# A change to a kernel

A Trainium2 kernel in Tile. Each change is traced through the code before it is run; then its result is given, and at the end why.

## The inputs

From the reference program:

~~~python
kernel_name = 'mk_prb_d4_jaxref_r8_f3f353'
~~~

The reference program's inputs, by name, type and shape:

~~~text
L0_attn_x: float32 [4, 256, 512]
L0_attn_wq: float32 [512, 512]
L0_attn_wk: float32 [512, 512]
L0_attn_wv: float32 [512, 512]
L0_attn_wo: float32 [512, 512]
L0_ffn_gate_qweight: int32 [64, 1376]
L0_ffn_gate_scales: float16 [4, 1376]
L0_ffn_gate_zeros: int32 [4, 172]
L0_ffn_up_qweight: int32 [64, 1376]
L0_ffn_up_scales: float16 [4, 1376]
L0_ffn_up_zeros: int32 [4, 172]
L0_ffn_down_qweight: int32 [172, 512]
L0_ffn_down_scales: float16 [11, 512]
L0_ffn_down_zeros: int32 [11, 64]
L1_attn_bv_q: float32 [4, 128]
L1_attn_bv_k: float32 [4, 128]
L1_attn_bv_v: float32 [4, 128]
L1_ffn_W: float32 [512, 512]
L1_ffn_b: float32 [512]
L1_ffn_A: float32 [64, 512]
L1_ffn_B: float32 [512, 64]
L1_ffn_gate_w: float32 [4, 512]
L1_ffn_gate_b: float32 [4]
L2_attn_Wqkv: float32 [6144, 512]
L2_attn_Wo: float32 [512, 4096]
L2_ffn_W_base: float32 [512, 512]
L2_ffn_b_base: float32 [512]
L2_ffn_A_w: float32 [16, 512]
L2_ffn_B_w: float32 [512, 16]
L2_ffn_router_w: float32 [8, 512]
L2_ffn_cores: float32 [8, 16, 16]
L3_attn_Wq: float32 [4096, 512]
L3_attn_bq: float32 [4096]
L3_attn_Wk: float32 [1024, 512]
L3_attn_bk: float32 [1024]
L3_attn_Wv: float32 [1024, 512]
L3_attn_bv: float32 [1024]
L3_attn_Wo: float32 [512, 4096]
L3_attn_M: float32 [8, 128, 128]
L3_attn_z: float32 [8, 128]
L3_ffn_weight_packed: int32 [131072]
L3_ffn_scale: float32 [512, 1]
L3_ffn_zero_point: float32 [512, 1]
L3_ffn_bias: float32 [512]
~~~

## The kernel

This version passes the check below. Parts that the changes do not touch are left out, as marked.

~~~python
from contextlib import ExitStack, contextmanager
import numpy as np
import concourse.bass as bass
import concourse.tile as tile
from concourse import mybir
from concourse.masks import make_identity, make_causal_mask
from concourse._compat import with_exitstack
F32 = mybir.dt.float32
F16 = mybir.dt.float16
I32 = mybir.dt.int32
F32R = mybir.dt.float32r
AF = mybir.ActivationFunctionType
ALU = mybir.AluOpType
AX = mybir.AxisListType
PSUM = bass.MemoryType.PSUM
P = 128
B, T, C = 4, 256, 512
NT = B * T // P
NC = C // P
NEG = -1e30
# ... lines 21 to 30 stand in the diff
RANK, EXPERTS = 16, 8
L3_HEADS, L3_G = 8, 4
ME = P + 1
@with_exitstack
def block_stack(ctx: ExitStack, tc: tile.TileContext, d: dict, out: bass.AP):
    nc = tc.nc
    const = ctx.enter_context(tc.tile_pool(name="const", bufs=1))
    small = ctx.enter_context(tc.tile_pool(name="small", bufs=4))
    lnp = ctx.enter_context(tc.tile_pool(name="lnp", bufs=2))
    banks = {}
    @contextmanager
    def psum_banks(name, **tags):
        with tc.tile_pool(name=name, bufs=1, space=PSUM) as pool:
            banks.update(pool=pool, tags=tags)
            yield
    def ps(tag, shape, name):
        return banks["pool"].tile(shape, F32, tag=tag, name=name, bufs=banks["tags"][tag])
    def bc(ap, axis, n):
        v = ap.unsqueeze(axis)
        shape = list(v.shape)
        shape[axis] = n
        return v.to_broadcast(shape)
    def add_bias(name, pool):
        row = pool.tile([P, C], F32, name=name + "_row")
        nc.gpsimd.dma_start(out=row, in_=bc(d[name], 0, P))
        for t in range(NT):
            nc.gpsimd.tensor_tensor(x_sb[:, t, :], x_sb[:, t, :], row, ALU.add)
    def load(pool, name, dtype=F32, eng=None):
        src = d[name]
        t = pool.tile(list(src.shape), dtype, tag=name, name=name + "_sb")
        (eng or nc.sync).dma_start(out=t, in_=src)
        return t
    def evac(i, dst, src):
        if i % 2:
            nc.scalar.copy(dst, src)
        else:
            nc.vector.tensor_copy(dst, src)
    def halves(pool, src, shape, name):
        hi = pool.tile(shape, F32R, tag="hi", name=name + "_hi")
        lo = pool.tile(shape, F32R, tag="lo", name=name + "_lo")
        nc.scalar.copy(hi, src)
        nc.vector.tensor_tensor(lo, src, hi.bitcast(F32), ALU.subtract)
        return hi, lo
    x_sb = const.tile([P, NT, C], F32, name="x_sb")
    def load_x(t):
        eng = nc.sync if t % 2 == 0 else nc.scalar
        eng.dma_start(out=x_sb[:, t, :], in_=d["x"][t * P : (t + 1) * P, :])
    for t in range(2):
        load_x(t)
    xT = const.tile([P, NC, B * T], F32, name="xT")
# ... lines 81 to 98 left out
    def normed(t, moments, patterns):
        xn = lnp.tile([P, C], F32, tag="xn", name=f"xn_{t}")
        dst, src = xn, x_sb[:, t, :]
        if patterns:
            before, after, sizes = patterns
            dst = xn.rearrange(after, **sizes)
            src = src.rearrange(before, **sizes)
# ... lines 106 to 112 left out
    def norm(patterns=None, keep=None):
# ... lines 114 to 121 left out
    def softmax(smp, s0, s1):
        p0 = smp.tile([P, 2, P], F32, tag="p0", name="p0")
        p1 = smp.tile([P, 2, 2 * P], F32, tag="p1", name="p1")
        nc.vector.tensor_tensor(p0, s0, bc(cmask[:, P : 2 * P], 1, 2), ALU.add)
        nc.vector.tensor_tensor(p1, s1, bc(cmask, 1, 2), ALU.add)
        return normalised(p0, p1)
    def normalised(p0, p1):
        nm = small.tile([P, 4], F32, tag="nm", name="nm")
        sums = small.tile([P, 4], F32, tag="sums", name="sums")
        nc.vector.tensor_reduce(nm[:, 0:2], p0, AX.X, ALU.max, negate=True)
        nc.vector.tensor_reduce(nm[:, 2:4], p1, AX.X, ALU.max, negate=True)
        for i in range(4):
            p = (p0 if i < 2 else p1)[:, i % 2, :]
            nc.scalar.activation(
                p, p, AF.Exp, bias=nm[:, i : i + 1], scale=1.0, accum_out=sums[:, i : i + 1]
            )
        rs = small.tile([P, 4], F32, tag="rs", name="rs")
        nc.vector.reciprocal(rs, sums)
        nc.gpsimd.tensor_tensor(p0, p0, bc(rs[:, 0:2], 2, P), ALU.mult)
        nc.gpsimd.tensor_tensor(p1, p1, bc(rs[:, 2:4], 2, 2 * P), ALU.mult)
        return p0, p1
    def transposed(smp, p0, p1):
        t0 = ps("T", [P, 2, 2 * P], "pT0")
# ... lines 145 to 148 left out
        nc.scalar.copy(q0, t0)
        t1 = ps("T", [P, 2, P], "pT1")
# ... lines 151 to 155 left out
    def layer0_attention(hook, aside):
        with (
            tc.tile_pool(name="a0w", bufs=1) as wp,
            tc.tile_pool(name="a0", bufs=2) as ap,
            tc.tile_pool(name="a0s", bufs=8) as smp,
            psum_banks("ps_a0", A=4, T=2, H=2),
        ):
            wq, wk = (wp.tile([P, NC, C], F32, name=n + "_sb") for n in ("wq", "wk"))
            first, second = slice(0, C // 2), slice(C // 2, C)
            nc.sync.dma_start(out=wq[:, :, first], in_=d["wq"][:, :, first])
            nc.scalar.dma_start(out=wk[:, :, first], in_=d["wk"][:, :, first])
            rope = load(wp, "rope0")
            swap = load(wp, "swap0", eng=nc.scalar)
            eo = load(wp, "eo0", eng=nc.scalar)
            for t in range(2, NT):
                load_x(t)
            nc.sync.dma_start(out=wq[:, :, second], in_=d["wq"][:, :, second])
            nc.scalar.dma_start(out=wk[:, :, second], in_=d["wk"][:, :, second])
            wv, wo = load(wp, "wv"), load(wp, "wo")
            vbuf = []
            for i in range(2):
                v = wp.tile([P, 2, 2, L0_PAIRS, 32], F32, name=f"v0_{i}")
# ... lines 178 to 184 stand in the diff
            mom = moments(range(2, NT))
            halves = [ps("H", [P, 2, T], f"half_{i}") for i in range(2)]
            halves = [x[:, i, :] for x in halves for i in range(2)]
            turns = []
            def hb():
                turns.append(0)
                return halves[len(turns) * 2 % 4 + len(turns) // 2 % 2]
            due = {}
            def at(h, *fs):
                due.setdefault(h, []).extend(fs)
            def turn(h, b):
                for k, t in enumerate((2 * b, 2 * b + 1)):
                    had = {}
                    def half(c0, t=t, had=had):
                        tp = had[c0] = hb().rearrange("p (c i) -> p c i", c=2)
                        for c in range(2):
                            f = slice((c0 + c) * P, (c0 + c + 1) * P)
                            nc.tensor.transpose(tp[:, c, :], had["xn"][:, f], ident)
                    def copy(c0, t=t, had=had):
                        evac(c0 // 2, xT[:, c0 : c0 + 2, t * P : (t + 1) * P], had[c0])
                    at(h, lambda t=t, had=had: had.update(xn=normed(t, mom, patterns)))
                    for c0 in (0, 2):
                        at(h + 2 + 2 * k, lambda c0=c0, f=half: f(c0))
                        at(h + 3 + 2 * k, lambda c0=c0, f=copy: f(c0))
            class Batch:
                def __init__(self, b):
                    self.b, self.cols = b, slice(b * T, (b + 1) * T)
                    self.qT = ap.tile([P, NC, T], F32, tag="qT", name=f"qT_{b}")
                    self.kT = ap.tile([P, NC, 2, T], F32, tag="kT", name=f"kT_{b}")
                    self.oT = ap.tile([P, NC, T], F32, tag="oT", name=f"oT_{b}")
                    self.v = vbuf[b % 2]
                def features(self, h, qk, blk):
                    had = {}
                    name = f"{self.b}_{qk}_{blk}"
                    def product():
                        pq = had["pq"] = hb()
                        for c in range(NC):
                            nc.tensor.matmul(
                                pq,
                                lhsT=(wq, wk)[qk][:, c, blk * P : (blk + 1) * P],
                                rhs=xT[:, c, self.cols],
                                start=c == 0,
                                stop=c == NC - 1,
                            )
                    def rotary():
                        for k, n in ((1, "qs"), (0, "qc")):
                            had[n] = ap.tile([P, T], F32, tag=n, name=n + name, bufs=3)
                            nc.vector.tensor_tensor(had[n], had["pq"], rope[:, 2 * qk + k, :], ALU.mult)
                    def rotate():
                        had["rot"] = hb()
                        nc.tensor.matmul(had["rot"], lhsT=swap, rhs=had["qs"], start=True, stop=True)
                    def add():
                        if qk == 0:
                            dst = self.qT[:, blk, :]
                        else:
                            dst = had["kk"] = ap.tile([P, T], F32, tag="kk", name="kk" + name)
                        nc.vector.tensor_tensor(dst, had["rot"], had["qc"], ALU.add)
                    def split():
                        dst, kk = self.kT[:, blk], had["kk"]
                        nc.scalar.activation(dst[:, 0, :], kk, AF.Copy, scale=eo[:, 0:1])
                        nc.vector.tensor_scalar(dst[:, 1, :], kk, eo[:, 1:2], None, ALU.mult)
# ... lines 246 to 251 left out
                def values(self, h, tt, half):
                    had = {}
                    def product():
                        pv = had["pv"] = hb()
                        t = 2 * self.b + tt
                        for c in range(NC):
                            nc.tensor.matmul(
                                pv,
                                lhsT=xT[:, c, t * P : (t + 1) * P],
                                rhs=wv[:, c, half * (C // 2) : (half + 1) * (C // 2)],
                                start=c == 0,
                                stop=c == NC - 1,
                            )
# ... lines 265 to 271 left out
                def output(self, h, tt, half):
                    had = {}
                    f = slice(half * (C // 2), (half + 1) * (C // 2))
                    def product():
                        po = had["po"] = hb()
                        for c in range(NC):
                            nc.tensor.matmul(
                                po,
                                lhsT=self.oT[:, c, tt * P : (tt + 1) * P],
                                rhs=wo[:, c, f],
                                start=c == 0,
                                stop=c == NC - 1,
                            )
                    def add():
                        xs = x_sb[:, 2 * self.b + tt, f]
                        nc.vector.tensor_tensor(xs, xs, had["po"], ALU.add)
                    at(h, product)
                    at(h + 1, add)
            rows = [slice(32 * i, 32 * i + 32) for i in range(4)]
            class Block:
                def __init__(self, u, blk):
                    self.u, self.blk = u, blk
                    self.p, self.keys = [], []
# ... lines 295 to 297 left out
                    self.s = [ps("A", [P, 2, n], f"s{part}_{self.blk}_{i}") for i in range(4)]
# ... lines 299 to 306 left out
                def masked(self, part, i):
# ... lines 308 to 313 left out
                                smp.tile([P, 2, 2], F32, tag="sums", name="sums"),
# ... lines 315 to 317 left out
                    p1, p0, nm, _, _ = self.p[i]
                    for e in range(2):
                        nc.vector.tensor_tensor_reduce(
# ... lines 321 to 323 left out
                            scale=-1.0,
# ... lines 325 to 329 left out
                def exponentials(self, e, i):
                    p1, p0, nm, sums, _ = self.p[i]
                    for part, p in ((1, p1), (0, p0)):
                        nc.scalar.activation(
# ... lines 334 to 337 left out
                            scale=-1.0,
                            accum_out=sums[:, e, part : part + 1],
                        )
                def normalise(self, e, i):
                    p1, p0, _, sums, rs = self.p[i]
# ... lines 343 to 350 left out
                def transpose(self, e, i):
                    p1, p0 = self.p[i][:2]
                    tp = ps("T", [P, 3, P], "pT")
                    for k, src in enumerate((p0[:, e, :], p1[:, e, 0:P], p1[:, e, P:T])):
                        nc.tensor.transpose(tp[:, k, :], src, ident)
                    self.turned = tp
                def copied(self, e, i):
                    self.keys.append(smp.tile([P, 3, P], F32, tag="keys", name="keys"))
# ... lines 359 to 372 left out
                def gathered(self, e, av):
                    dst = self.u.oT[:, self.blk, :]
# ... lines 375 to 391 left out
            for h in range(-20, -4):
                for f in due.pop(h, ()):
                    f()
            blocks = []
            E = mybir.EngineType
            with tc.manual_schedule(engines={E.PE, E.DVE, E.Activation, E.Pool}):
                def start(part, n):
                    if part:
                        blocks.append(Block(batches[n // NC], n % NC))
                    blocks[n].scores(part)
                for part in (1, 0):
                    start(part, 0)
                    for i in range(4):
                        blocks[0].masked(part, i)
                for h in range(end + 20):
                    n, s = divmod(h, 8)
                    b, k = divmod(h, span)
                    if k == 2 and b + 1 < B:
                        turn(h, b + 1)
                        batches.append(Batch(b + 1))
# ... lines 412 to 419 left out
                    if k == 17 and 1 <= b < B or h == end:
                        for i in range(4):
                            batches[b - 1].output(h + (2 if h < end else 1) * i, i // 2, i % 2)
                    part = int(s < 4)
                    if s % 4 == 0 and n + 1 < N:
                        start(part, n + 1)
                    if s % 4 == 0 and 8 <= h < len(heads) + 8:
                        m, e, _ = heads[h - 8]
                        av = blocks[m].values(e)
                        at(h + 1, lambda m=m, e=e, av=av: blocks[m].gathered(e, av))
                    if h < len(heads):
                        blocks[n].exponentials(*heads[h][1:])
                    if 1 <= h <= len(heads):
                        m, e, i = heads[h - 1]
                        blocks[m].normalise(e, i)
                    if n + 1 < N:
                        blocks[n + 1].masked(part, s % 4)
                    if 4 <= h < len(heads) + 4:
                        m, e, i = heads[h - 4]
                        blocks[m].copied(e, i)
                    if 3 <= h < len(heads) + 3:
                        m, e, i = heads[h - 3]
# ... lines 442 to 448 stand in the diff
        q = pool.tile(shape, I32, tag="nib", name=name)
        nc.vector.tensor_scalar(
# ... lines 451 to 586 stand in the diff
                        rhs=wd[:, k, :],
# ... lines 588 to 596 stand in the diff
        nc.vector.tensor_scalar(hard, hard, 2.0, -1.0, ALU.mult, ALU.add)
        nc.vector.tensor_tensor(hard, hard, mean.to_broadcast(shape), ALU.mult)
        nc.vector.tensor_tensor(hard, hard, w, ALU.subtract)
        nc.vector.tensor_tensor(hard, hard, w, ALU.add)
        return hard
    def layer1(w):
        with (
            tc.tile_pool(name="l1", bufs=1) as lp,
            tc.tile_pool(name="l1s", bufs=2) as sp,
            psum_banks("ps_l1s", A=2, V=2, M=2, T=2),
        ):
            H = L1_HEADS
            full = lp.tile([P, P], F32, name="full")
            nc.gpsimd.memset(full, 1.0)
            mag = lp.tile([P, 2, H], F32, name="mag")
            nc.scalar.activation(mag, w["bqk"], AF.Abs)
            pm = ps("M", [P, 2, H], "alpha")
            nc.tensor.matmul(pm, lhsT=full, rhs=mag, start=True, stop=True)
            alpha = lp.tile([P, 2, H], F32, name="alpha_qk")
            nc.vector.tensor_scalar(alpha, pm, 1.0 / P, None, ALU.mult)
            qk = signs(lp, w["bqk"], alpha, [P, 2, H], "qk")
            bind = lp.tile([P, H], F32, name="bind")
            nc.vector.tensor_tensor(bind, qk[:, 0, :], qk[:, 1, :], ALU.mult)
            alpha_v = lp.tile([P, H, 1], F32, name="alpha_v")
            nc.vector.tensor_reduce(
                alpha_v[:, :, 0], w["bv"], AX.X, ALU.add, apply_absolute_value=True
            )
            nc.vector.tensor_scalar(alpha_v, alpha_v, 1.0 / P, None, ALU.mult)
            vbind = signs(lp, w["bv"], alpha_v, [P, H, P], "v")
            vbind = vbind.rearrange("p h d -> p (h d)")
            val = lp.tile([P, NT, C], F32, name="val")
            norm(
                keep=lambda t, xn: nc.gpsimd.tensor_tensor(val[:, t, :], xn, vbind, ALU.mult),
            )
            qry = lp.tile([P, H, B * T], F32, name="qry")
            for half in range(2):
                cols = slice(half * 512, half * 512 + 512)
                for h in range(H):
                    nc.vector.tensor_scalar(
                        qry[:, h, cols], xT[:, h, cols], bind[:, h : h + 1], None, ALU.mult
                    )
            lowT = lp.tile([MAX_R + 1, B * T], F32, name="lowT")
            nc.gpsimd.memset(lowT[MAX_R : MAX_R + 1, :], 1.0)
            for g in range(NT // 4):
                n = MAX_R + 4
                pr = ps("M", [P, 4, n], f"rank_{g}")
                for i in range(4):
                    t = 4 * g + i
                    for c in range(NC):
                        nc.tensor.matmul(
                            pr[:, i, :],
                            lhsT=xT[:, c, t * P : (t + 1) * P],
                            rhs=w["rank"][:, c, :],
                            start=c == 0,
                            stop=c == NC - 1,
# ... lines 652 to 671 left out
                tp = ps("T", [MAX_R, 4, P], f"lowT_{g}")
# ... lines 673 to 679 left out
                s0 = ps("A", [P, 2, 2 * P], f"l1s0_{b}_{hp}")
                s1 = ps("A", [P, 2, P], f"l1s1_{b}_{hp}")
# ... lines 682 to 713 left out
            def outputs(b, att):
                for tt in range(2):
                    t = 2 * b + tt
                    cols = slice(t * P, (t + 1) * P)
                    po = ps("V", [P, C], f"l1o_{t}")
                    for c in range(NC):
                        nc.tensor.matmul(
                            po, lhsT=xT[:, c, cols], rhs=w["w1"][:, c, :], start=c == 0, stop=False
# ... lines 722 to 750 left out
    def layer2(w):
        with (
            tc.tile_pool(name="l2", bufs=1) as lp,
            tc.tile_pool(name="l2w", bufs=2) as wp,
            tc.tile_pool(name="l2a", bufs=3) as ap,
            tc.tile_pool(name="l2s", bufs=3) as smp,
            psum_banks("ps_l2s", A=2, V=2, M=2, T=2),
        ):
# ... lines 759 to 769 left out
            pr = ps("M", [P, NT, n], "route")
# ... lines 771 to 788 left out
            for g in range(NT // 4):
                tp = ps("T", [P, 4, P], f"zT_{g}")
# ... lines 791 to 797 left out
                nc.scalar.activation(
# ... lines 799 to 801 left out
                    scale=32.0 / 16.0,
                )
            pc = ps("M", [P, C], "core_out")
# ... lines 805 to 807 left out
            def project(g, b):
                wqkv, _ = ahead[g]
                cols = slice(b * T, (b + 1) * T)
                qT = ap.tile([P, L2_QH, T], F32, tag="q2", name=f"q2_{g}_{b}")
                kv = ap.tile([P, 2, T], F32, tag="kv2", name=f"kv2_{g}_{b}", bufs=2)
                def rotate(dst, src, tab):
                    shape = list(src.shape)
# ... lines 815 to 822 left out
                    pq = ps("M", [P, 2, T], f"pq2_{g}_{b}_{hp}")
# ... lines 824 to 834 left out
                pk = ps("M", [P, 2, T], f"pkv2_{g}_{b}")
# ... lines 836 to 857 left out
            def scores(u, hp):
                qT, kv, _ = u
                s0 = ps("A", [P, 2, P], "l2s0")
                s1 = ps("A", [P, 2, 2 * P], "l2s1")
# ... lines 862 to 872 left out
            def values(g, b, u, hp, p):
                _, kv, oT = u
                q0, q1 = transposed(smp, *p)
                av = ps("V", [P, 2, T], "av2")
# ... lines 877 to 883 left out
                _, wo = ahead[g]
                for tt in range(2):
                    t = 2 * b + tt
                    cols = slice(t * P, (t + 1) * P)
                    po = ps("M", [P, C], f"po2_{g}_{t}")
                    if g == 0:
                        for c in range(NC):
                            nc.tensor.matmul(
                                po, lhsT=xT[:, c, cols], rhs=w["w2"][:, c, :], start=c == 0, stop=False
# ... lines 893 to 915 left out
    def layer3_weights(pool):
# ... lines 917 to 919 left out
        for h in range(L3_HEADS):
            raw = pool.tile([P, L3_G, C], F32, tag="raw", name=f"raw_{h}")
# ... lines 922 to 928 left out
    def layer3(w):
        with (
            tc.tile_pool(name="l3", bufs=1) as lp,
            tc.tile_pool(name="l3s", bufs=2) as sp,
            psum_banks("ps_l3s", A=2, V=2, M=2, T=2),
        ):
            scale = lp.tile([P, C], F32, name="scale3")
# ... lines 936 to 952 left out
            for t in range(NT):
                hi, lo = halves(sp, xT[:, :, t * P : (t + 1) * P], [P, NC, P], f"x3_{t}")
                po = ps("V", [P, C], f"w3_{t}")
# ... lines 956 to 968 left out
            for half in range(2):
                cols = slice(half * 512, half * 512 + 512)
                sig = sp.tile([P, L3_HEADS, 512], F32, tag="sig", name=f"sig_{half}")
                for h in range(L3_HEADS):
                    pq = ps("M", [P, 512], f"q3_{half}_{h}")
# ... lines 974 to 981 left out
                    q = sp.tile([P, 512], F32, tag="q3", name=f"qb_{half}_{h}")
                    e = sp.tile([P, 512], F32, tag="e3", name=f"e_{half}_{h}")
# ... lines 984 to 986 left out
                    nc.vector.scalar_tensor_tensor(sig[:, h, :], q, 0.0, e, ALU.max, ALU.add)
                for i in range(4):
                    t = 4 * half + i
                    at = slice(i * P, (i + 1) * P)
                    ret = sp.tile([P, L3_HEADS, P], F32, tag="ret", name=f"ret_{t}")
                    for h0 in range(0, L3_HEADS, 3):
                        n = min(3, L3_HEADS - h0)
                        pn = ps("A", [P, n, ME], f"num_{t}_{h0}")
                        for k in range(n):
                            nc.tensor.matmul(
                                pn[:, k, :],
                                lhsT=sig[:, h0 + k, at],
# ... lines 999 to 1002 left out
                        den = small.tile([P, n], F32, tag="den", name=f"den_{t}_{h0}")
                        nc.vector.tensor_scalar(den, pn[:, :, P], 1e-6, None, ALU.add)
                        nc.vector.reciprocal(den, den)
                        nc.vector.tensor_tensor(
                            ret[:, h0 : h0 + n, :], pn[:, :, 0:P], bc(den, 2, P), ALU.mult
                        )
                    retT = sp.tile([P, L3_HEADS, P], F32, tag="retT", name=f"retT_{t}")
                    for g in range(2):
                        tp = ps("T", [P, 4, P], f"retT_{t}_{g}")
# ... lines 1012 to 1014 left out
                    po = ps("V", [P, C], f"o3_{t}")
                    for h in range(L3_HEADS):
                        nc.tensor.matmul(
                            po,
# ... lines 1019 to 1022 left out
                        )
                    nc.vector.tensor_tensor(x_sb[:, t, :], x_sb[:, t, :], po, ALU.add)
                    store(t)
    def store(t):
        nc.sync.dma_start(out=out[t * P : (t + 1) * P, :], in_=x_sb[:, t, :])
    def layer1_weights(pool):
        w = {n: load(pool, n) for n in ("w1", "rank", "bqk")}
        w["b1"] = pool.tile([MAX_R + 1, C], F32, name="b1")
        nc.sync.dma_start(out=w["b1"][0:MAX_R, :], in_=d["b1_rank"])
        nc.sync.dma_start(out=w["b1"][MAX_R : MAX_R + 1, :], in_=d["b1_bias"])
        w["gate_b"] = pool.tile([P, 4], F32, name="gate_b")
        nc.gpsimd.dma_start(out=w["gate_b"], in_=bc(d["gate_b"], 0, P))
        w["bv"] = pool.tile([P, L1_HEADS, P], F32, name="bv")
        nc.gpsimd.dma_start(out=w["bv"], in_=bc(d["bv"], 0, P))
# ... lines 1037 to 1055 stand in the diff
            layer1(w1)
        w_last = layer3_weights(w3p)
        layer2(w2)
        layer3(w_last)
def _rope(n, half):
    inv = (1.0 / 10000.0 ** (np.arange(half, dtype=np.float32) / np.float32(half))).astype(np.float32)
    ang = np.outer(inv, np.arange(n, dtype=np.float32)).astype(np.float32)
    return np.cos(ang), np.sin(ang)
def _constants():
    c, s = _rope(T, 8)
    c, s = np.tile(c, (16, 1)), np.tile(s, (16, 1))
    rope0 = np.stack([0.25 * c, 0.25 * s, c, s], 1).astype(np.float32)
    swap0 = np.zeros((P, P), np.float32)
    for m in range(P):
        if m % 16 < 8:
            swap0[m + 8, m] = -1.0
        else:
            swap0[m - 8, m] = 1.0
    even = (np.arange(P) % 32 < 16).astype(np.float32)
    c, s = _rope(T, 64)
    c, s = np.tile(c, (2, 1)), np.concatenate([s, -s])
    k = np.float32(1.0) / np.sqrt(np.float32(P))
    return {
# ... lines 1079 to 1084 stand in the diff
    if order is not None:
# ... lines 1086 to 1109 stand in the diff
    a["rank"] = _chunked(np.concatenate([i["L1_ffn_A"], i["L1_ffn_gate_w"]]).T)
    a["b1_rank"] = i["L1_ffn_B"].T
    a["b1_bias"] = i["L1_ffn_b"][None]
    a["gate_b"] = i["L1_ffn_gate_b"]
    a["bqk"] = np.stack([i["L1_attn_bv_q"].T, i["L1_attn_bv_k"].T], 1)
    a["bv"] = i["L1_attn_bv_v"]
    wqkv = i["L2_attn_Wqkv"].T
    nq, nkv = L2_GROUPS * L2_QH * P, L2_GROUPS * P
    parts = [
        wqkv[:, :nq].reshape(C, L2_GROUPS, -1),
        wqkv[:, nq : nq + nkv].reshape(C, L2_GROUPS, -1),
        wqkv[:, nq + nkv :].reshape(C, L2_GROUPS, -1),
    ]
    wqkv = np.concatenate(parts, -1).reshape(NC, P, L2_GROUPS, 6 * P)
    a["wqkv"] = wqkv.transpose(2, 1, 0, 3)
    a["wo2"] = i["L2_attn_Wo"].T.reshape(L2_GROUPS, L2_QH, P, C).transpose(0, 2, 1, 3)
    a["w2"] = _chunked(i["L2_ffn_W_base"].T)
    a["ar"] = _chunked(np.concatenate([i["L2_ffn_A_w"], i["L2_ffn_router_w"]]).T)
    a["cores"] = i["L2_ffn_cores"].reshape(EXPERTS * RANK, RANK).T
    a["bw"] = i["L2_ffn_B_w"].T
    a["b2"] = i["L2_ffn_b_base"]
    m, k, q = np.meshgrid(np.arange(2), np.arange(2), np.arange(P), indexing="ij")
    order3 = (2 * P * m + 2 * q + k).reshape(NC, P)
    wq3 = i["L3_attn_Wq"].reshape(L3_HEADS, L3_G, P, C)[:, 0].reshape(L3_HEADS * P, C)
    a["wq3"] = _chunked(wq3.T, order3)
    a["bq3"] = i["L3_attn_bq"].reshape(L3_HEADS, L3_G, P)[:, 0].T
    a["wo3"] = i["L3_attn_Wo"].T.reshape(L3_HEADS, L3_G, P, C).transpose(0, 2, 1, 3)
    a["mz"] = np.concatenate([i["L3_attn_M"], i["L3_attn_z"][:, :, None]], -1).transpose(1, 0, 2)
    a["pk3"] = _chunked(i["L3_ffn_weight_packed"].reshape(C, C // 2).T)
# ... lines 1139 to 1141 left out
    return {k: np.ascontiguousarray(v) for k, v in a.items()}
def kernel(**inputs):
    import concourse.bacc as bacc
    from concourse.bass_utils import run_bass_kernel_spmd
    arrays = _arrays({k: np.asarray(v) for k, v in inputs.items()})
    nc = bacc.Bacc("TRN2", target_bir_lowering=False, num_devices=1)
    d = {
        k: nc.dram_tensor(f"in_{k}", v.shape, mybir.dt.from_np(v.dtype), kind="ExternalInput").ap()
        for k, v in arrays.items()
    }
    out = nc.dram_tensor("out_x", (B * T, C), F32, kind="ExternalOutput").ap()
# ... lines 1153 to 1155 left out
    return r.results[0]["out_x"].reshape(B, T, C)
~~~

## The check

Each version is built for the chip and then run in the instruction-level simulator with its race detector on. The run must end, and the outputs must be finite and agree with the reference within bounds. A version can fail by a data race, a semaphore race, a deadlock, NaN or inf, wrong values, a read of memory that it has not written, or a refusal by the build. The simulator fills memory that was never written with NaN and refuses most reads of bytes that still belong to an earlier tile. Tile gives a tile its slot at its first write; tiles of one tag take their slots in the order in which the code first writes them, while other ready work may be reordered; a deadlock over slots is found when the kernel is built. The race detector takes semaphore waits and drains, with what follows from them, as order. Queue order serves between TensorE's matmuls and transposes, except in the row-tile case below; on another engine it does not order a compute instruction's write after an earlier compute instruction's read, whatever the distance. It also counts as data races, when nothing orders them, two engines on one PSUM bank and 32-partition quadrant, reads included; two matmuls from different row tiles of one tiling mode into one bank and quadrant; and two Pool instructions in which different Q7 cores both read or both write the same 16 partitions, the cores being counted from each operand's start partition. A wait on an engine's compute instruction covers its earlier compute instructions. Most reads of SBUF or PSUM bytes last written under another tensor's name are refused, padding included.

## Change 1, to the kernel above

~~~diff
--- before.py
+++ after.py
@@ -21,10 +21,9 @@
 LOOKAHEAD = 2
 L0_PAIRS = 16
 INTER, PACK = 1376, 8
-ROWS = INTER // PACK
-TAIL = ROWS - P
-SLICE = 3 * P
-NBLK = 12
+NBLK = 11
+ROWS = NBLK * P // PACK
+READY = 8
 L1_HEADS = 4
 MAX_R = 64
 L2_GROUPS, L2_QH = 8, 4
@@ -178,7 +177,7 @@
                 nc.gpsimd.memset(v, 0.0)
                 vbuf.append(v)
             hook()
-            patterns = ("p (r h j) -> p j h r", "p (j h r) -> p j h r", dict(j=4, h=2))
+            patterns = ("p (c r j) -> p c j r", "p (c j r) -> p c j r", dict(c=4, j=8))
             mom = moments((0, 1))
             for t in range(2):
                 turned(t, normed(t, mom, patterns))
@@ -442,7 +441,7 @@
                         blocks[m].transpose(e, i)
                     for f in due.pop(h, ()):
                         f()
-                    if h % 4 == 3 and aside:
+                    if h % 2 and aside:
                         aside.pop(0)()
                 assert not due and not aside
     def nibbles(pool, src, shift, shape, name):
@@ -451,136 +450,164 @@
             q, src, shift, 15, ALU.logical_shift_right, ALU.bitwise_and
         )
         return q
-    def zero_points(dst, z, s):
-        nc.vector.scalar_tensor_tensor(dst, z, 1.0, s, ALU.add, ALU.mult)
-    def dequantize(pool, dst, q, s, zp, shape, name):
-        t = pool.tile(shape, F32, tag="deq", name=name)
-        nc.vector.tensor_tensor(t, q, s, ALU.mult)
-        nc.gpsimd.tensor_tensor(dst, t, zp, ALU.subtract)
     class GateUp:
-        def __init__(self, pool, slices):
-            self.pool, self.slices = pool, (slices,)
-            self.raw, self.built = {}, {}
+        def __init__(self, pool, raw, ready, dram):
+            self.pool, self.raw, self.ready = pool, raw, ready
+            self.built = {}
+            self.z = dram.tile([2, 4, NBLK, P], F16, name="gu_z1")
+            self.down_zp = dram.tile([NBLK, C], F32, name="down_zp")
         def load(self):
-            for m in ("gate", "up"):
-                s = self.pool.tile([P, 4, SLICE], F16, tag=m + "s", name=m + "_s", bufs=1)
-                z = self.pool.tile([P, P + 64], I32, tag=m + "z", name=m + "_z", bufs=1)
-                q = self.pool.tile([P, 4, SLICE], I32, tag=m + "q", name=m + "_q", bufs=1)
-                for h in range(2):
-                    half = slice(64 * h, 64 * h + 64)
-                    nc.sync.dma_start(out=q[half], in_=d[m + "_q"])
-                    nc.gpsimd.dma_start(out=s[half], in_=bc(d[m + "_s"], 1, 16))
-                    nc.gpsimd.dma_start(out=z[half], in_=bc(d[m + "_z"], 1, 16))
-                top = q[64:128]
-                nc.vector.tensor_scalar(top, top, 16, None, ALU.logical_shift_right)
-                self.raw[m] = q, s, z
-        def pieces(self, jj):
-            steps, ws = [], []
-            def one(m):
-                q, s, z = self.raw[m]
-                t = {}
-                def zeros(h):
-                    if h == 0:
-                        t["zi"] = self.pool.tile([P, SLICE], I32, tag="zi", name=f"{m}_zi_{jj}", bufs=1)
-                    for at, n, src in ((P * h, P, 0), (2 * P + 64 * h, 64, P)):
-                        nc.vector.tensor_scalar(
-                            t["zi"][:, at : at + n],
-                            z[:, src : src + n],
-                            4 * (jj + 4 * h),
-                            15,
-                            ALU.logical_shift_right,
-                            ALU.bitwise_and,
-                        )
-                def points():
-                    t["zp"] = self.pool.tile([P, SLICE], F32, tag="zp", name=f"{m}_zp_{jj}", bufs=1)
-                    zero_points(t["zp"], t["zi"], s[:, jj, :])
-                    w = self.slices[(jj - 1) % len(self.slices)]
-                    ws.append(w.tile([P, 4, SLICE], F32, tag=m, name=f"{m}_w_{jj}"))
-                def chunk(w, c):
-                    qq = nibbles(self.pool, q[:, jj, :], 4 * c, [P, SLICE], f"{m}_n_{jj}_{c}")
-                    dequantize(
-                        self.pool, w[:, c, :], qq, s[:, jj, :], t["zp"], [P, SLICE], f"{m}_t_{jj}_{c}"
-                    )
-                steps.extend(lambda h=h: zeros(h) for h in range(2))
-                steps.append(points)
-                steps.extend(lambda c=c: chunk(ws[-1], c) for c in range(4))
-            for m in ("gate", "up"):
-                one(m)
-            self.built[jj] = ws
-            return steps
-        def build(self, jj):
-            for f in self.pieces(jj):
-                f()
-            return self.built[jj]
-    def down_weights(pool, tmp):
-        wd = pool.tile([P, NBLK, C], F32, name="wd")
-        for part in range(2):
-            q = tmp.tile([P, C], I32, tag="dq", name=f"dq_{part}", bufs=1)
-            s = tmp.tile([P, C], F16, tag="ds", name=f"ds_{part}", bufs=1)
-            z = tmp.tile([P, C // PACK], I32, tag="dz", name=f"dz_{part}", bufs=1)
-            if part == 0:
-                nc.sync.dma_start(out=q, in_=d["down_q"][0:P, :])
-                nc.gpsimd.dma_start(out=s, in_=bc(d["down_s"][0:8, :], 1, 16))
-                nc.gpsimd.dma_start(out=z, in_=bc(d["down_z"][0:8, :], 1, 16))
-            else:
-                for t in (q, s, z):
-                    nc.gpsimd.memset(t, 0)
-                for h in range(2):
-                    at = 64 * h
-                    nc.sync.dma_start(out=q[at : at + TAIL], in_=d["down_q"][P:ROWS, :])
-                    for t, n in ((s, "down_s"), (z, "down_z")):
-                        nc.gpsimd.dma_start(out=t[at : at + 32], in_=bc(d[n][8:10, :], 1, 16))
-                        nc.gpsimd.dma_start(
-                            out=t[at + 32 : at + TAIL], in_=bc(d[n][10:11, :], 1, TAIL - 32)
-                        )
-                top = q[64:128]
-                nc.vector.tensor_scalar(top, top, 16, None, ALU.logical_shift_right)
-            zi = tmp.tile([P, C // PACK, PACK], I32, tag="dzi", name=f"dzi_{part}", bufs=1)
-            for j in range(PACK):
-                nc.vector.tensor_scalar(
-                    zi[:, :, j], z, 4 * j, 15, ALU.logical_shift_right, ALU.bitwise_and
-                )
-            zp = tmp.tile([P, C], F32, tag="dzp", name=f"dzp_{part}", bufs=1)
-            zero_points(zp, zi.rearrange("p r j -> p (r j)"), s)
-            for j in range(8 if part == 0 else 4):
-                qq = nibbles(tmp, q, 4 * j, [P, C], f"dn_{part}_{j}")
-                dequantize(tmp, wd[:, 8 * part + j, :], qq, s, zp, [P, C], f"dt_{part}_{j}")
-        return wd
-    def layer0_ffn(gu):
+            self.shift = load(self.pool, "shift", I32)
+            self.s16 = load(self.pool, "gu_s", F16)
+            self.zw = load(self.pool, "gu_z", I32)
+            self.dzw = load(self.pool, "down_z", I32)
+            ds = self.raw.tile([P, 4, P], F16, tag="z", name="ds_rows")
+            self.ds = ds[0:NBLK].rearrange("p c i -> p (c i)")
+            nc.sync.dma_start(out=self.ds, in_=d["down_s"])
+            self.s = self.pool.tile([P, 2, NBLK, 4], F32, name="gu_s32")
+        def points(self):
+            n = 2 * 4 * NBLK
+            zi = self.pool.tile([n, 8, 16], I32, name="gu_zi")
+            dzi, zp = (self.raw.tile([P, 4, P], I32, tag="q", name=k) for k in ("d_zi", "d_zp"))
+            dzi, zp = (x[0:NBLK].rearrange("p c i -> p (c i)") for x in (dzi, zp.bitcast(F32)))
+            dz3 = dzi.rearrange("p (r j) -> p r j", j=PACK)
+            def nibble(j):
+                for dst, src in ((zi[:, j, :], self.zw), (dz3[:, :, j], self.dzw)):
+                    nc.vector.tensor_scalar(
+                        dst, src, 4 * j, 15, ALU.logical_shift_right, ALU.bitwise_and
+                    )
+            def finish():
+                nc.vector.tensor_copy(self.s, self.s16)
+                z1 = self.pool.tile([n, P], F16, name="gu_z16")
+                nc.vector.tensor_scalar(z1, zi.rearrange("p j r -> p (j r)"), 1.0, None, ALU.add)
+                nc.sync.dma_start(out=self.z.rearrange("m c b i -> (m c b) i"), in_=z1)
+                nc.vector.scalar_tensor_tensor(zp, dzi, 1.0, self.ds, ALU.add, ALU.mult)
+                nc.sync.dma_start(out=self.down_zp, in_=zp)
+            return [lambda j=j: nibble(j) for j in range(8)] + [finish]
+        def pieces(self, blk):
+            steps = []
+            self.built[blk] = ws = []
+            for m, name in enumerate(("gate", "up")):
+                had = {}
+                def fetch(m=m, name=name, had=had):
+                    q = had["q"] = self.raw.tile([P, 4, P], I32, tag="q", name=f"{name}_q_{blk}")
+                    nc.sync.dma_start(out=q, in_=bc(d[name + "_q"][:, blk], 0, 8))
+                    z = had["z"] = self.raw.tile([P, 4, P], F16, tag="z", name=f"{name}_z_{blk}")
+                    nc.sync.dma_start(out=z, in_=bc(self.z[m, :, blk], 0, P))
+                def nibble(had=had):
+                    nc.vector.tensor_scalar(
+                        had["q"], had["q"], self.shift, 15, ALU.logical_shift_right, ALU.bitwise_and
+                    )
+                def whole(name=name, had=had):
+                    w = self.ready.tile([P, 4, P], F32R, tag=name, name=f"{name}_w_{blk}")
+                    nc.vector.tensor_tensor(w, had["q"], had["z"], ALU.subtract)
+                    ws.append(w)
+                steps.append([fetch, nibble, whole])
+            (fg, ng, wg), (fu, nu, wu) = steps
+            return [lambda: (fg(), fu()), ng, wg, nu, wu]
+    def layer0_ffn(gu, w1_load):
+        E = mybir.EngineType
         with (
             tc.tile_pool(name="f0", bufs=1) as fp,
             tc.tile_pool(name="f0d", bufs=2) as tmp,
-            tc.tile_pool(name="f0s", bufs=1) as slices,
-            psum_banks("ps_f0", A=2, V=2, M=2, T=2),
         ):
-            gu.slices = slices, gu.slices[0]
             hT = fp.tile([P, NBLK, B * T], F32, name="hT")
-            wd = None
-            for jj in range(4):
-                wg, wu = gu.built.get(jj) or gu.build(jj)
-                if jj == 1:
-                    wd = down_weights(fp, tmp)
-                for half in range(2):
+            wd = fp.tile([P, NBLK, C], F32, name="wd")
+            def down_weights(m):
+                q = tmp.tile([P, C], I32, tag="dq", name=f"dq_{m}")
+                nc.sync.dma_start(out=q, in_=bc(d["down_q"][:, m], 0, 8))
+                s = tmp.tile([P, C], F16, tag="ds", name=f"ds_{m}")
+                nc.sync.dma_start(out=s, in_=bc(d["down_s"][m], 0, P))
+                zp = tmp.tile([P, C], F32, tag="dzp", name=f"dzp_{m}")
+                nc.sync.dma_start(out=zp, in_=bc(gu.down_zp[m], 0, P))
+                nc.vector.tensor_scalar(
+                    q, q, gu.shift, 15, ALU.logical_shift_right, ALU.bitwise_and
+                )
+                w = wd[:, m, :]
+                nc.vector.tensor_tensor(w, q, s, ALU.mult)
+                nc.gpsimd.tensor_tensor(w, w, zp, ALU.subtract)
+            with (
+                tc.tile_pool(name="f0x", bufs=1) as xp,
+                psum_banks("ps_f0", F=8),
+                tc.manual_schedule(engines={E.PE, E.DVE, E.Activation, E.Pool}),
+            ):
+                hi, lo = (xp.tile([P, NC, B * T], F32R, name=n) for n in ("x_hi", "x_lo"))
+                def split(half, c):
                     cols = slice(half * 512, half * 512 + 512)
-                    for i, blk in enumerate((jj, jj + 4, 8 + jj)):
-                        pg = ps("A", [P, 512], f"pg_{jj}_{half}_{i}")
-                        pu = ps("V", [P, 512], f"pu_{jj}_{half}_{i}")
-                        for w, dst in ((wg, pg), (wu, pu)):
-                            for c in range(NC):
+                    nc.scalar.copy(hi[:, c, cols], xT[:, c, cols])
+                    nc.vector.tensor_tensor(
+                        lo[:, c, cols], xT[:, c, cols], hi[:, c, cols].bitcast(F32), ALU.subtract
+                    )
+                class Sum:
+                    def __init__(self, blk, half, m):
+                        self.s = [gu.s[:, m, blk, g : g + 1] for g in range(4)]
+                        cols = slice(half * 512, half * 512 + 512)
+                        self.parts = []
+                        w = gu.built[blk][m]
+                        for g in range(4):
+                            p = ps("F", [P, 512], f"gu_{m}_{blk}_{half}_{g}")
+                            for k, x in enumerate((hi, lo)):
                                 nc.tensor.matmul(
-                                    dst,
-                                    lhsT=w[:, c, i * P : (i + 1) * P],
-                                    rhs=xT[:, c, cols],
-                                    start=c == 0,
-                                    stop=c == NC - 1,
+                                    p, lhsT=w[:, g, :], rhs=x[:, g, cols], start=k == 0, stop=k == 1
                                 )
-                        sg = tmp.tile([P, 512], F32, tag="sg", name=f"sg_{jj}_{half}_{i}")
-                        nc.scalar.activation(sg, pg, AF.Sigmoid)
-                        nc.vector.tensor_tensor(sg, sg, pg, ALU.mult)
-                        nc.vector.tensor_tensor(hT[:, blk, cols], sg, pu, ALU.mult)
-            for t in range(NT):
-                po = ps("M", [P, C], f"dn_{t}")
-                for k in range(NBLK):
+                            self.parts.append(p)
+                    def scaled(self):
+                        self.a = xp.tile([P, 512], F32, tag="sa", name="sa", bufs=5)
+                        self.b = xp.tile([P, 512], F32, tag="sb", name="sb", bufs=2)
+                        for g, t in enumerate((self.a, self.b)):
+                            nc.scalar.activation(t, self.parts[g], AF.Copy, scale=self.s[g])
+                        for g, t in enumerate((self.a, self.b), 2):
+                            nc.vector.scalar_tensor_tensor(
+                                t, self.parts[g], self.s[g], t, ALU.mult, ALU.add
+                            )
+                    def added(self):
+                        nc.gpsimd.tensor_tensor(self.a, self.a, self.b, ALU.add)
+                class Gated:
+                    def __init__(self, blk, half, g, u):
+                        self.dst = hT[:, blk, half * 512 : half * 512 + 512]
+                        self.g, self.u = g, u
+                    def sigmoid(self):
+                        self.sg = xp.tile([P, 512], F32, tag="sg", name="sg", bufs=2)
+                        nc.scalar.activation(self.sg, self.g.a, AF.Sigmoid)
+                    def product(self):
+                        nc.gpsimd.tensor_tensor(self.sg, self.sg, self.g.a, ALU.mult)
+                    def store(self):
+                        nc.vector.tensor_tensor(self.dst, self.sg, self.u.a, ALU.mult)
+                for c in range(NC):
+                    split(0, c)
+                todo = []
+                for blk in range(READY, NBLK):
+                    todo.extend(gu.pieces(blk))
+                subs = [(blk, half, m) for blk in range(NBLK) for half in range(2) for m in range(2)]
+                sums, gated = [], []
+                for u in range(len(subs) + 6):
+                    if u < len(subs):
+                        blk, half, m = subs[u]
+                        sums.append(Sum(blk, half, m))
+                        sums[u].scaled()
+                        if u < 2:
+                            split(1, 2 * u)
+                            split(1, 2 * u + 1)
+                    if 1 <= u <= len(subs):
+                        sums[u - 1].added()
+                    if u % 2 and 3 <= u < len(subs) + 2:
+                        blk, half, _ = subs[u - 3]
+                        gated.append(Gated(blk, half, sums[u - 3], sums[u - 2]))
+                        gated[-1].sigmoid()
+                        gated[-1].product()
+                    if u % 2 == 0 and gated and u // 2 - 2 < len(gated):
+                        gated[u // 2 - 2].store()
+                    if u >= 4 and todo:
+                        todo.pop(0)()
+                    if u in (len(subs) - 6, len(subs) - 3):
+                        down_weights((u - len(subs)) // 3 + 2)
+            with psum_banks("ps_f1", D=8):
+                w1_load()
+                def output(t, po):
+                    o16 = tmp.tile([P, C], F16, tag="o16", name=f"o16_{t}")
+                    nc.scalar.copy(o16, po)
+                    nc.vector.tensor_tensor(x_sb[:, t, :], x_sb[:, t, :], o16, ALU.add)
+                def product(t, po, k):
                     nc.tensor.matmul(
                         po,
                         lhsT=hT[:, k, t * P : (t + 1) * P],
@@ -588,9 +615,19 @@
                         start=k == 0,
                         stop=k == NBLK - 1,
                     )
-                o16 = tmp.tile([P, C], F16, tag="o16", name=f"o16_{t}")
-                nc.scalar.copy(o16, po)
-                nc.vector.tensor_tensor(x_sb[:, t, :], x_sb[:, t, :], o16, ALU.add)
+                first = [ps("D", [P, C], f"dn_{t}") for t in range(4)]
+                for k in range(NBLK):
+                    if k >= 2:
+                        down_weights(k)
+                    for t in range(4):
+                        product(t, first[t], k)
+                for t in range(4):
+                    output(t, first[t])
+                for t in range(4, NT):
+                    po = ps("D", [P, C], f"dn_{t}")
+                    for k in range(NBLK):
+                        product(t, po, k)
+                    output(t, po)
     def signs(pool, w, mean, shape, name):
         hard = pool.tile(shape, F32, tag=name, name=name + "_hard")
         nc.vector.tensor_scalar(hard, w, 0.0, None, ALU.is_ge)
@@ -1037,19 +1074,26 @@
         return w
     def layer2_weights(pool):
         return {n: load(pool, n) for n in ("w2", "ar", "cores", "bw")}
+    early = ExitStack()
+    w1 = {}
     with (
-        tc.tile_pool(name="gu", bufs=2) as gup,
-        tc.tile_pool(name="gus", bufs=1) as gus,
+        tc.tile_pool(name="gu", bufs=1) as gup,
+        tc.tile_pool(name="gur", bufs=2) as raw,
+        tc.tile_pool(name="gus", bufs=READY) as ready,
+        tc.tile_pool(name="dram", bufs=1, space=bass.MemoryType.DRAM) as dram,
     ):
-        gu = GateUp(gup, gus)
+        gu = GateUp(gup, raw, ready, dram)
         aside = []
         def hook():
             gu.load()
-            aside.extend(gu.pieces(0))
+            aside.extend(gu.points())
+            for blk in range(READY):
+                aside.extend(gu.pieces(blk))
+        def w1_load():
+            pool = early.enter_context(tc.tile_pool(name="w1", bufs=1, side="right"))
+            w1.update(layer1_weights(pool))
         layer0_attention(hook, aside)
-        early = ExitStack()
-        w1 = layer1_weights(early.enter_context(tc.tile_pool(name="w1", bufs=1, side="right")))
-        layer0_ffn(gu)
+        layer0_ffn(gu, w1_load)
     with tc.tile_pool(name="w3", bufs=1) as w3p:
         w2 = layer2_weights(w3p)
         with early:
@@ -1079,6 +1123,7 @@
         "rope2": np.stack([k * c, k * s, c, s], 1).astype(np.float32),
         "rope0": rope0,
         "swap0": swap0,
+        "shift": 4 * (np.arange(P, dtype=np.int32)[:, None] // 16),
         "eo0": np.stack([even, 1 - even], 1),
     }
 def _chunked(w, order=None):
@@ -1086,24 +1131,28 @@
         w = w[order.reshape(-1)]
     return w.reshape(-1, P, w.shape[1]).transpose(1, 0, 2)
 def _arrays(i):
-    j, h, r = np.meshgrid(np.arange(4), np.arange(2), np.arange(64), indexing="ij")
-    order0 = (8 * r + 4 * h + j).reshape(4, P)
+    c, j, r = np.meshgrid(np.arange(4), np.arange(8), np.arange(16), indexing="ij")
+    order0 = (P * c + 8 * r + j).reshape(4, P)
     a = dict(_constants())
     a["x"] = i["L0_attn_x"].reshape(B * T, C)
     for n in ("wq", "wk", "wv"):
         a[n] = _chunked(i["L0_attn_" + n].T, order0)
     a["wo"] = _chunked(i["L0_attn_wo"].T)
-    def sliced(w):
-        w = w.reshape(-1, ROWS, 2, 4).transpose(0, 3, 2, 1)
-        pad = np.zeros((*w.shape[:3], 64 - TAIL), w.dtype)
-        tail = np.concatenate([w[..., P:], pad], -1)
-        return np.concatenate([w[:, :, 0, :P], w[:, :, 1, :P], tail[:, :, 0], tail[:, :, 1]], -1)
+    def padded(w, axis, n):
+        shape = list(w.shape)
+        shape[axis] = n - shape[axis]
+        return np.concatenate([w, np.zeros(shape, w.dtype)], axis)
+    scales, zeros = [], []
     for m in ("gate", "up"):
-        a[m + "_q"] = sliced(i[f"L0_ffn_{m}_qweight"])
-        a[m + "_s"] = sliced(i[f"L0_ffn_{m}_scales"])
-        z = i[f"L0_ffn_{m}_zeros"]
-        a[m + "_z"] = np.concatenate([z, np.zeros((len(z), 64 - TAIL), z.dtype)], 1)
-    a["down_q"] = i["L0_ffn_down_qweight"]
+        q = padded(i[f"L0_ffn_{m}_qweight"], 1, NBLK * P).reshape(4, 16, NBLK, 16, 8)
+        a[m + "_q"] = q.transpose(1, 2, 0, 4, 3).reshape(16, NBLK, 4, P)
+        s = padded(i[f"L0_ffn_{m}_scales"], 1, NBLK * P).reshape(4, NBLK, 16, 8)
+        scales.append(s.transpose(3, 2, 1, 0).reshape(P, NBLK, 4))
+        zeros.append(padded(i[f"L0_ffn_{m}_zeros"], 1, ROWS).reshape(4 * NBLK, 16))
+    a["gu_s"] = np.stack(scales, 1)
+    a["gu_z"] = np.concatenate(zeros)
+    q = padded(i["L0_ffn_down_qweight"], 0, ROWS).reshape(NBLK, 16, C)
+    a["down_q"] = q.transpose(1, 0, 2)
     a["down_s"] = i["L0_ffn_down_scales"]
     a["down_z"] = i["L0_ffn_down_zeros"]
     a["w1"] = _chunked(i["L1_ffn_W"].T)
~~~

### Trace

1. The diff, hunk by hunk.
   - Constants: `NBLK` 12 to 11, `ROWS` now 11·128/8 = 176, new `READY = 8`; `TAIL` and `SLICE` go.
   - Attention: xn pattern is now `(c r j) -> c j r`, c=4, j=8. `aside` pops on every odd h.
   - `GateUp`: raw tags q and z (2 slots each), ready tags gate and up (8 each), DRAM tiles `gu_z1` and `down_zp`, int32 pointer scalar `shift`.
   - `layer0_ffn`: F32R `x_hi`/`x_lo`, PSUM tag F=8 under a manual schedule, tags sa=5, sb=2, sg=2; then D=8. w1 is loaded between the phases.
   - Pools: gu, gur, gus, dram; `early` and `w1` are created first.
   - Host: `shift`, `order0`, padded and permuted quantised arrays.

2. Does the input order agree? `order0` at (c,j,r) is 128c+8r+j. The xn pattern places input (c r j) at (c j r), the same map. `gate_q` starts as (4,16,NBLK,16,8) and becomes (16,NBLK,4,128), so `bc(..., 0, 8)` puts word row r on partition 16j+r. `shift` there is 4·(p//16) = 4j, hence the nibble for input 128c+8r+j. wq, wk and wv use `order0` too. Input orders match.

3. Output order: column i = 16j+r' of block blk is feature 128·blk+8r'+j. The scales' `transpose(3, 2, 1, 0)` places that feature on partition 16j+r'. For zeros, row m·44+c·11+blk holds 16 words, `zi[:, j, :]` takes nibble j, and `"p j r -> p (j r)"` gives the same i. The DRAM view `(m c b) i` has 2·4·11 = 88 rows, matching `z1`. For down, word row 16·blk+r with nibble 4j is feature 128·blk+8r+j on partition 16j+r, which is hT's partition.

4. Is the padding finite? Features 1376..1407 have scale 0, so gate and up are 0, sigmoid is 0.5 and hT is 0. Down's padded q is 0 and its weight is -(z+1)·s of group 10, finite. Every hT row is written. The product is 0.

5. Arithmetic: w = q-(z+1) lies in -16..14, exact in F32R and F16. Per group, s·(w·x) summed over four g equals the old (q·s-(z+1)·s)·x. x is hi plus lo, so the rounding of hi is carried by lo. `o16` keeps its F16 rounding.

6. Raw slots. Tag z is written in the order ds, gate_z_0, up_z_0; tag q in the order d_zi, d_zp, gate_q_0, up_q_0. Could block 0's fetch close a cycle? Its DMAs wait for `finish`, whose DVE ops and the two stores precede it and need nothing from it. Later fetches wait only for the previous block's `whole`. Only rows 0:11 of ds, d_zi and d_zp are written, and only those are read, under the same names.

7. DRAM tiles: `self.z` is written by the DMA in `finish` and read by `bc(self.z[m, :, blk], 0, P)`; `down_zp` likewise. Two DMAs on one queue are not ordered, as the Trainium skill's page on DMA says, so a semaphore wait is needed. Both buffers are pool tiles, so the read-after-write is tracked by Tile and the wait is generated. The dram pool outlives `layer0_ffn`.

8. `aside` holds 9 + 8·5 = 49 steps. With 16 blocks of 8 heads, the h loop reaches at least 128 trips, giving at least 64 odd values. `assert not due and not aside` holds. Eight gate and eight up tiles fill the eight slots exactly.

9. FFN trips. `subs` has 44 entries, u = 4·blk+2·half+m.
   - u=0: half 0 of hi/lo is already split; half 1 is split at u=0 and 1, first used at u=2.
   - u=3: Gated(0) takes sums 0 and 1, both `added` at u=1 and 2.
   - u=4: store 0 uses index 0.
   - u=45: Gated 21. u=46: store 21. u=48: 22 < 22 is false.
   - `down_weights` at u=38 gives 0, at u=41 gives 1; the second phase builds 2..10.

10. Can the manual order deadlock on slots? a_u reuses the slot of a_(u-5): an even predecessor is last read by Pool's product at u-2, an odd one by store at u-2. b_u waits for `added` at u-1. sg n, at u=2n+3, waits for store n-2 at u=2n. At u=4 five a tiles are live against `bufs=5`. All releases precede the new writes in code order.

11. Ready slots in the FFN: the 15 `todo` steps run at u=4..18. Block 8's gate is written at u=6 into gate_0's slot, last read at u=2; block 9's at u=11 against gate_1's last read at u=6; block 10's at u=16 against u=10. Block 8 is first needed at u=32. No wait points forward.

12. PSUM: each part is 512 fp32, one bank, four per Sum, so Sum u takes banks freed by the ScalarE and VectorE reads of earlier Sums. Each bank holds one group, read after its stop and by one engine. In the second phase four interleaved groups are in four banks, and t=4..7 take the other four. No zero region is shared.

13. Space in bytes per partition, beyond the common pools. New gu: about 32+192+64+256+352+512+256 = 1664; gur 6144; gus 32768; together 40576. The old gu and gus: 19968 raw + 9216 work + 12288 = 41472. Attention therefore shrinks. New FFN peak: 40576 + hT and wd 67584 + f0d 12288 + f0x 51200 = 171648. The old attention peak was, from printed tiles, 41472 + a0w about 53792 + a0 about 40960 + a0s about 36864 = about 173088, taking `smp` defaults for p0 and p1, whose lines are left out. The new peak is below one that already fitted. w1 (about 13440) arrives after f0x's 51200 is released.

14. Operand legality: `scalar_tensor_tensor` takes one PSUM tensor, `self.parts[g]`, and one SBUF tensor. GpSimd sees only SBUF. The int32 pointer scalar for a shift is legal, since the Trainium skill's page on DVE scalar operands says 4-byte pointer scalars arrive as raw bits in bit-vector mode. The immediate of 15 is the same as in `nibbles`. Both F32R matmul operands are written as F32R by ScalarE or VectorE. No sync DMA casts: F16 to F16, int32 to int32, F32 to F32. The split partition shape [8,16,...] onto [128,...] is the form the removed `bc(..., 1, 16)` loads had.

15. w1: `w1.update(...)` fills the dict before `layer1(w1)`. Its right-side pool sits in `early`, outliving the left-side pools, closed by `with early`. The reuse of f0x's bytes waits on that pool's releases.

16. Weighing: no fault is found. The riskiest new access is the zero-point round trip through `gu_z1`, closed by the tracked tile write in `finish` before `fetch`; next is SBUF space, closed by the comparison with the old attention peak. The forecast is that the version passes.

Verdict before the run: it passes the check (chance of passing: 83 in 100).

### Result

The version passed the check. It also gave the right result on a Trainium2 chip.

## Why change 1 passed

A near version read memory that it had not written, or went out of bounds:

~~~text
RuntimeError: Attempt to read data for sbuf tensor x_hi_3485 (id: 640) accessed memory that's potentially conflicting with
  - qc3_1_2_2703 (line 230, id: 530)
  - qc3_0_3_2931 (line 230, id: 565)
  - qc3_1_3_2987 (line 230, id: 574)
~~~

From that version to this one:

~~~diff
--- before.py
+++ after.py
@@ -586,6 +586,7 @@
                         sums.append(Sum(blk, half, m))
                         sums[u].scaled()
-                        if u < 4:
-                            split(1, u)
+                        if u < 2:
+                            split(1, 2 * u)
+                            split(1, 2 * u + 1)
                     if 1 <= u <= len(subs):
                         sums[u - 1].added()
~~~

The easiest place to break was the second half of `x_hi` and `x_lo`. `Sum` number 2 is block 0, half 1, m 0. Its loop `for g in range(4)` reads `x[:, g, cols]`, so it needs all four chunks of half 1 at u=2. `Sum(blk, half, m)` is built before the splits of its own trip. `if u < 2:` with `split(1, 2 * u)` and `split(1, 2 * u + 1)` writes chunks 0 and 1 at u=0 and chunks 2 and 3 at u=1, all before that read.

The near version had `if u < 4:` and `split(1, u)`. Chunks 2 and 3 of half 1 then came at u=2 and u=3, both after the matmuls of `Sum` 2 in code order. Its run refused a read of `x_hi` over bytes last written as `qc` tiles of attention, which fits those two unwritten chunks. The message does not name the reading instruction, so the matmul of `Sum` 2 is the likely reader.

The deciding rule, that most reads of bytes last written under another tensor's name are refused, comes from the check and the message. The order of writes and reads comes from the code.

The trace in hindsight. One count in step 10 is false, without effect on the verdict: at u=4 four `a` tiles are live in code order, not five, since `a` of sum 0 is last read by Pool's product at u=3. The conclusions of the other steps stand. Step 9 decided it: "half 1 is split at u=0 and 1, first used at u=2". Recounting gives four chunks written by the end of u=1 and read first by sum 2. Its final weighing in step 16 ranked `gu_z1` and SBUF space above this place, although the near version broke here.

Step 13's sums recount to 171648 and about 173088, but the second rests on left-out lines for the attention p tiles. Step 8's trip count rests on left-out definitions of `heads` and `end`. The pass settles that the space fits and that the trips suffice, and also the doubts over slot order, the DRAM round trip and the int32 pointer scalar beside an immediate. The chip run gave the right result too.

To carry over. When a tile's writes are spread over the trips of a pipelined loop, list for each chunk the trip that writes it and the first trip that reads it, and within a shared trip check which call stands first in the code.
